# A change to a kernel

A Trainium2 kernel in Tile for eight cores. Each change is traced through the code before it is run; then its result is given, and at the end why.

## The inputs

From the reference program:

~~~python
kernel_name = 'mk_early_fusion_d1_tok_img1024_r4_02913f'
~~~

The reference program's inputs, by name, type and shape, before any split over the cores:

~~~text
x: bfloat16 [8, 256, 256, 3]
txt: bfloat16 [8, 128, 256]
L0_tok_ccm: bfloat16 [3, 3]
L0_tok_ccm_bias: bfloat16 [3]
L0_tok_shifts: bfloat16 [3, 16]
L0_tok_slopes: bfloat16 [3, 16]
L0_tok_conv_w: bfloat16 [3, 1]
L0_tok_conv_b: bfloat16 [1]
L0_attn_W_DKV: bfloat16 [256, 64]
L0_attn_W_UK: bfloat16 [64, 256]
L0_attn_W_UV: bfloat16 [64, 256]
L0_attn_W_UQ: bfloat16 [256, 256]
L0_attn_W_O: bfloat16 [256, 256]
L0_ffn_router_w: bfloat16 [256, 8]
L0_ffn_w1: bfloat16 [8, 256, 1024]
L0_ffn_w2: bfloat16 [8, 1024, 256]
L0_ffn_bias: bfloat16 [1, 1, 256]
~~~

## The kernel

This version passes the check below. Parts that the changes do not touch are left out, as marked.

~~~python
from contextlib import ExitStack
from concourse import bass, mybir
import concourse.tile as tile
from concourse.kernels.custom_comms.operand import get_peer_info
from concourse.libnrt import ArmIdentity
FP = mybir.dt.float32
BF = mybir.dt.bfloat16
HF = mybir.dt.float16
I32 = mybir.dt.int32
ALU = mybir.AluOpType
ACTF = mybir.ActivationFunctionType
AX = mybir.AxisListType
ET = mybir.EngineType
GROUPS = [list(range(8))]
NEG = -1.0e30
NB = 8
OW = 64
WARM = 9
def input_shard_spec():
    eight = ("core_a", "core_b", "hbm")
    return {
        "x": (eight, None, None, None),
        "txt": (eight, None, None),
    }
def kernel(tc, ins, outs):
    nc = tc.nc
    V, S, G, T = nc.vector, nc.scalar, nc.gpsimd, nc.tensor
    out = outs[0]
    with (
        tc.sbuf_pool(name="cst", bufs=1) as cst,
        ExitStack() as ctx,
        ExitStack() as fixed,
    ):
        fixed.enter_context(tc.manual_schedule(engines={ET.PE, ET.Activation, ET.DVE, ET.Pool}))
        NP = 48 + 48 + 9 + 3 + 3 + 1
        prb = cst.tile([128, NP + 256], BF, name="prb")
        off = {}
        o = 0
        for nm, n in (("L0_tok_shifts", 48), ("L0_tok_slopes", 48), ("L0_tok_ccm", 9),
                      ("L0_tok_ccm_bias", 3), ("L0_tok_conv_w", 3), ("L0_tok_conv_b", 1),
                      ("L0_ffn_bias", 256)):
            off[nm] = o
            o += n
        def load_param(eng, nm, n):
            ap = ins[nm]
            if len(ap.shape) > 1:
                ap = ap[tuple(slice(None) for _ in ap.shape)].flatten()
            else:
                ap = ap[:]
            eng.dma_start(out=prb[:, off[nm]:off[nm] + n], in_=ap.partition_broadcast(128))
        xt = cst.tile([128, 2, 768], BF, name="xt")
        load_param(nc.sync, "L0_tok_ccm", 9)
        load_param(nc.scalar, "L0_tok_ccm_bias", 3)
        load_param(nc.scalar, "L0_tok_shifts", 48)
        nc.sync.dma_start(
            out=xt[:], in_=ins["x"][0].rearrange("(h p) w c -> p h (w c)", p=128)
        )
        load_param(nc.scalar, "L0_tok_slopes", 48)
        load_param(nc.sync, "L0_tok_conv_w", 3)
        load_param(nc.sync, "L0_tok_conv_b", 1)
        txb = cst.tile([128, 256], BF, name="txb")
        nc.sync.dma_start(out=txb[:], in_=ins["txt"][0])
        wdkv = cst.tile([128, 2, 64], BF, name="wdkv")
        nc.sync.dma_start(out=wdkv[:], in_=ins["L0_attn_W_DKV"].rearrange("(k p) f -> p k f", p=128))
        wuk = cst.tile([128, 2, 256], BF, name="wuk")
        for half in range(2):
            nc.sync.dma_start(out=wuk[64 * half:64 * half + 64, 0, :], in_=ins["L0_attn_W_UK"][:, :])
            nc.sync.dma_start(out=wuk[64 * half:64 * half + 64, 1, :], in_=ins["L0_attn_W_UV"][:, :])
        wuq = cst.tile([128, 2, 256], BF, name="wuq")
        nc.sync.dma_start(out=wuq[:], in_=ins["L0_attn_W_UQ"].rearrange("(k p) f -> p k f", p=128))
        rw = cst.tile([128, 2, 8], BF, name="rw")
        nc.sync.dma_start(out=rw[:], in_=ins["L0_ffn_router_w"].rearrange("(k p) f -> p k f", p=128))
        load_param(nc.sync, "L0_ffn_bias", 256)
        w1 = cst.tile([128, 8, 2, 1024], BF, name="w1")
        w2 = cst.tile([128, 8, 8, 256], BF, name="w2")
        for e in range(8):
            nc.sync.dma_start(out=w1[:, e], in_=ins["L0_ffn_w1"][e].rearrange("(k p) f -> p k f", p=128))
            nc.sync.dma_start(out=w2[:, e], in_=ins["L0_ffn_w2"][e].rearrange("(k p) f -> p k f", p=128))
        w1x = cst.tile([128, 2, 1024], BF, name="w1x")
        w2x = cst.tile([128, 8, 256], BF, name="w2x")
        wo = cst.tile([128, 2, 256], BF, name="wo")
        nc.sync.dma_start(out=wo[:], in_=ins["L0_attn_W_O"].rearrange("(k p) f -> p k f", p=128))
        wrm = cst.tile([128, 512], BF, name="wrm")
        V.memset(wrm[:], 0.0)
        with tc.psum_pool(name="wps", bufs=1) as wpool:
            wps = wpool.tile([128, 512], FP, name="wps")
            for _ in range(WARM):
                T.matmul(wps[:], wrm[:, 0:128], wrm[:], start=True, stop=True)
        dd = cst.tile([128, 128], I32, name="dd")
        G.iota(dd[:], [[1, 128]], base=128, channel_multiplier=-1)
        pgi = cst.tile([128, 4], I32, name="pgi")
        G.iota(pgi[:], [[-32, 4]], base=0, channel_multiplier=1)
        ones = cst.tile([128, 128], BF, name="ones")
        G.memset(ones[:], 1.0)
        cm3 = cst.tile([128, 384], BF, name="cm3")
        G.memset(cm3[:], 0.0)
        G.affine_select(out=cm3[:], in_=cm3[:], pattern=[[-1, 384]],
                        compare_op=ALU.is_ge, fill=NEG, base=256, channel_multiplier=1)
        cmaskT = cst.tile([128, 2, 128], BF, name="cmaskT")
        G.memset(cmaskT[:], 0.0)
        G.affine_select(out=cmaskT[:], in_=cmaskT[:], pattern=[[0, 2], [1, 128]],
                        compare_op=ALU.is_ge, fill=NEG, base=0, channel_multiplier=-1)
        identf = cst.tile([128, 128], FP, name="identf")
        identh = cst.tile([128, 128], HF, name="identh")
        dm = cst.tile([128, 128], I32, name="dm")
        V.tensor_scalar(dm[:], dd[:], 31, None, op0=ALU.bitwise_and)
        rep = cst.tile([128, 128], BF, name="rep")
        V.tensor_scalar(rep[:], dm[:], 0.0, None, op0=ALU.is_equal)
        prm = cst.tile([128, NP], FP, name="prm")
        def P(nm, a, b):
            return prm[:, off[nm] + a:off[nm] + b]
        oc = off["L0_tok_ccm"]
        V.tensor_copy(prm[:, oc:oc + 9], prb[:, oc:oc + 9])
        rcd = cst.tile([128, 9, 128], BF, name="rcd")
        dcd = cst.tile([128, 9, 128], BF, name="dcd")
        def make_rcd(d):
            for c in range(3):
                k = c * 3 + d
                V.tensor_scalar(rcd[:, k, :], rep[:], P("L0_tok_ccm", k, k + 1), None, op0=ALU.mult)
        make_rcd(0)
        V.tensor_copy(prm[:, oc + 9:oc + 12], prb[:, oc + 9:oc + 12])
        ident = cst.tile([128, 128], BF, name="ident")
        V.tensor_scalar(ident[:], dd[:], 128.0, None, op0=ALU.is_equal)
        make_rcd(1)
        G.tensor_copy(identf[:], ident[:])
        G.tensor_tensor(dcd[:], ident[:].unsqueeze(1).to_broadcast([128, 9, 128]),
                        P("L0_tok_ccm", 0, 9).unsqueeze(2).to_broadcast([128, 9, 128]), op=ALU.mult)
        G.tensor_copy(identh[:], ident[:])
        ut = cst.tile([128, 128], BF, name="ut")
        G.memset(ut[:], 1.0)
        G.affine_select(out=ut[:], in_=ut[:], pattern=[[1, 128]],
                        compare_op=ALU.is_gt, fill=0.0, base=0, channel_multiplier=-1)
        io8 = cst.tile([128, 8], FP, name="io8")
        G.iota(io8[:], [[1, 8]], base=0, channel_multiplier=0, allow_small_or_imprecise_dtypes=True)
        io128 = cst.tile([128, 128], BF, name="io128")
        G.iota(io128[:], [[1, 128]], base=0, channel_multiplier=0, allow_small_or_imprecise_dtypes=True)
        lti = cst.tile([128, 64], FP, name="lti")
        G.iota(lti[:], [[-1, 8], [1, 8]], base=0, channel_multiplier=0, allow_small_or_imprecise_dtypes=True)
        lt = cst.tile([128, 64], FP, name="lt")
        nhalf = cst.tile([128, 3], FP, name="nhalf")
        V.memset(nhalf[:], -0.5)
        pga = cst.tile([128, 4], FP, name="pga")
        pgm = cst.tile([128, 4], FP, name="pgm")
        V.tensor_scalar(pga[:], pgi[:], 0.0, None, op0=ALU.is_ge)
        V.tensor_scalar(pgm[:], pgi[:], 32.0, None, op0=ALU.is_lt)
        V.tensor_tensor(pgm[:], pgm[:], pga[:], op=ALU.mult)
        rowone = cst.tile([128, 1], FP, name="rowone")
        V.tensor_scalar(rowone[:], dm[:, 16:17], 0.0, None, op0=ALU.is_equal)
        lowm = cst.tile([128, 1], FP, name="lowm")
        V.tensor_scalar(lowm[:], dm[:, 0:1], 16.0, None, op0=ALU.is_gt)
        V.scalar_tensor_tensor(lowm[:], dm[:, 0:1], 0.0, lowm[:], op0=ALU.is_equal, op1=ALU.add)
        V.tensor_copy(prm[:, 0:96], prb[:, 0:96])
        sel = cst.tile([128, 2, 12, 4], FP, name="sel")
        V.tensor_tensor(
            sel[:].rearrange("p a b c -> p (a b) c"),
            prm[:, 0:96].rearrange("p (a c) -> p a c", c=4),
            pgm[:].unsqueeze(1).to_broadcast([128, 24, 4]), op=ALU.mult)
        shsl = cst.tile([128, 2, 12], FP, name="shsl")
        V.tensor_reduce(shsl[:].rearrange("p a b -> p (a b)"),
                        sel[:].rearrange("p a b c -> p (a b) c"), axis=AX.X, op=ALU.add)
        sim = cst.tile([128, 12, 32], BF, name="sim")
        sin = cst.tile([128, 12, 32], HF, name="sin")
        V.tensor_copy(prm[:, oc + 12:NP], prb[:, oc + 12:NP])
        V.tensor_tensor(sim[:], rep[:, 0:32].unsqueeze(1).to_broadcast([128, 12, 32]),
                        shsl[:, 1, :].unsqueeze(2).to_broadcast([128, 12, 32]), op=ALU.mult)
        bcw = cst.tile([128, 3], FP, name="bcw")
        V.tensor_tensor(bcw[:], P("L0_tok_ccm_bias", 0, 3), P("L0_tok_conv_w", 0, 3), op=ALU.mult)
        coef = cst.tile([128, 12], FP, name="coef")
        V.tensor_tensor(coef[:], shsl[:, 0, :], shsl[:, 1, :], op=ALU.mult)
        V.tensor_tensor(coef[:].rearrange("p (d t) -> p d t", t=4),
                        coef[:].rearrange("p (d t) -> p d t", t=4),
                        P("L0_tok_conv_w", 0, 3).unsqueeze(2).to_broadcast([128, 3, 4]), op=ALU.mult)
        V.scalar_tensor_tensor(sin[:], rep[:, 0:32].unsqueeze(1).to_broadcast([128, 12, 32]), -1.0,
                               coef[:].unsqueeze(2).to_broadcast([128, 12, 32]),
                               op0=ALU.mult, op1=ALU.mult)
        h = cst.tile([128, 3, 256], FP, name="h")
        nhi = cst.tile([128, 1], FP, name="nhi")
        dlow = cst.tile([128, 128], HF, name="dlow")
        negh = cst.tile([128, 128], HF, name="negh")
        negi = cst.tile([128, 128], BF, name="negi")
        wq = cst.tile([128, 2, 16, 2, 16], BF, name="wq")
        wk_ = cst.tile([128, 16, 2, 16], BF, name="wk_")
        wd2 = cst.tile([128, 2, 2, 64], BF, name="wd2")
        for c in range(2):
            G.tensor_copy(wd2[:, :, c, :], wdkv[:])
            for k in range(2):
                G.tensor_copy(wq[:, k, :, c, :], wuq[:, k, :].rearrange("p (h d) -> p h d", d=16))
            G.tensor_copy(wk_[:, :, c, :], wuk[:, 0, :].rearrange("p (h d) -> p h d", d=16))
        va = cst.tile([128, 3, 16, 17], HF, name="va")
        mpad = cst.tile([128, 3, 4, 128], BF, name="mpad")
        G.memset(va[:], 1.0)
        G.memset(mpad[:], 0.0)
        edges = cst.tile([128, 3, NB], FP, name="edges")
        for k, e0 in enumerate((128, 128 + OW, 127)):
            G.iota(edges[:, k, :], [[OW, NB]], base=e0, channel_multiplier=0, allow_small_or_imprecise_dtypes=True)
        xv = xt[:].rearrange("p h (w c) -> p c h w", c=3)
        l1mv = cst.tile([128, 3, 4], FP, name="l1mv")
        xn = cst.tile([128, 3, 256], FP, name="xn")
        xh = cst.tile([128, 2, 384], HF, name="xh")
        xl = cst.tile([128, 2, 384], HF, name="xl")
        def keep_warm(tile_, n):
            for _ in range(n):
                T.matmul(tile_[:, 0:512], wrm[:, 0:128], wrm[:], start=True, stop=True)
        def ln_stats(src, mv, nm):
            st = cst.tile([128, 6], FP, name=nm)
            V.bn_stats(st[:], src)
            V.bn_aggr(mv[:, 0:2], st[:])
            V.tensor_scalar(mv[:, 2:3], mv[:, 1:2], 1e-5, None, op0=ALU.add)
            G.tensor_tensor(mv[:, 3:4], mv[:, 2:3], nhalf[:, 0:1], op=ALU.pow)
        def ln_apply(src, mv, dst):
            V.tensor_scalar(dst, src, mv[:, 0:1], mv[:, 3:4], op0=ALU.subtract, op1=ALU.mult)
        with (
            tc.sbuf_pool(name="tk", bufs=3) as tk,
            tc.psum_pool(name="pg", bufs=2) as pg,
            tc.psum_pool(name="pm_", bufs=2) as pm_,
            tc.psum_pool(name="pn", bufs=1) as pn,
        ):
            nps = pn.tile([128, 512], FP, name="nps")
            gbs, gss = {}, {}
            l1s2 = cst.tile([128, 6], FP, name="l1s2")
            def gpoint(d, ip):
                gp = pg.tile([128, 1024], FP, name="gp")
                for c in range(3):
                    for i2 in range(2):
                        i = 2 * ip + i2
                        T.matmul(gp[:, i2 * 512:(i2 + 1) * 512],
                                 rcd[32 * i:32 * i + 32, c * 3 + d, :],
                                 xv[32 * i:32 * i + 32, c],
                                 start=(c == 0), stop=(c == 2), tile_position=(32 * i, 0))
                gb = tk.tile([128, 1024], HF, name="gb", tag="gb", bufs=6)
                S.activation(gb[:], gp[:], ACTF.Identity, bias=P("L0_tok_ccm_bias", d, d + 1))
                gbs[d, ip] = gb
            def gplain(d):
                gd = pn.tile([128, 512], FP, name="gd")
                for c in range(3):
                    T.matmul(gd[:], dcd[:, c * 3 + d, :], xv[:, c], start=(c == 0), stop=(c == 2))
                gs_ = tk.tile([128, 512], FP, name="gs_", tag="gs_", bufs=3)
                S.activation(gs_[:], gd[:], ACTF.Identity, bias=bcw[:, d:d + 1], scale=P("L0_tok_conv_w", d, d + 1))
                gss[d] = gs_
            def shift(d, t):
                return shsl[:, 0, d * 4 + t:d * 4 + t + 1]
            rs = {}
            def mask(d, ip, t):
                r = tk.tile([128, 1024], BF, name="r", tag="r", bufs=10)
                V.tensor_scalar(r[:], gbs[d, ip][:], shift(d, t), None, op0=ALU.is_gt)
                rs[d, ip, t] = r
            def sums(d, t, mps):
                for dst, w, st, sp in ((mps, sim, t == 0, t == 3),
                                       (nps, sin, d == 0 and t == 0, d == 1 and t == 3)):
                    for i in range(4):
                        T.matmul(dst[32 * i:32 * i + 32, :], w[:, d * 4 + t, :],
                                 rs[d, i // 2, t][:, (i % 2) * 512:(i % 2 + 1) * 512],
                                 start=st, stop=sp, tile_position=(0, 32 * i))
            def masks_tile(t, tt, mn):
                rs_ = []
                for ip in range(2):
                    r = tk.tile([128, 2, 256], BF, name="r2", tag="r2", bufs=8)
                    V.tensor_scalar(r[:], gbs[2, ip][:].rearrange("p (i h w) -> p i h w", i=2, h=2)[:, :, tt, :],
                                    shift(2, t), None, op0=ALU.is_gt)
                    rs_.append(r)
                for o, w in ((0, sim), (256, sin)):
                    for i in range(4):
                        T.matmul(mn[32 * i:32 * i + 32, o:o + 256], w[:, 8 + t, :], rs_[i // 2][:, i % 2, :],
                                 start=(t == 0 and o == 0), stop=(t == 3 and o == 256), tile_position=(0, 32 * i))
            m0 = pm_.tile([128, 512], FP, name="mps", tag="mps")
            m1 = pm_.tile([128, 512], FP, name="mps", tag="mps")
            gpoint(0, 0)
            gpoint(0, 1)
            keep_warm(m0, 3)
            gpoint(1, 0)
            gplain(0)
            keep_warm(m0, 2)
            gpoint(1, 1)
            for t in range(4):
# ... lines 275 to 281 left out
                if t == 1:
                    S.copy(h[:, 2, :], txb[:])
                    gplain(1)
                if t == 2:
                    gpoint(2, 1)
            ms = tk.tile([128, 512], FP, name="ms", bufs=1)
            S.copy(ms[:], m0[:])
            V.tensor_scalar(nhi[:], lowm[:], -1.0, None, op0=ALU.add)
            V.tensor_scalar(lt[:], lti[:], 0.0, None, op0=ALU.is_lt)
            V.tensor_scalar(negi[:], ident[:], -1.0, None, op0=ALU.mult)
            V.tensor_scalar(negh[:], identh[:], -1.0, None, op0=ALU.mult)
            V.tensor_scalar(dlow[:], identh[:], lowm[:], None, op0=ALU.mult)
            mask(1, 0, 0)
            mask(1, 1, 0)
            sums(1, 0, m1)
            mask(1, 0, 1)
            mask(1, 1, 1)
            sums(1, 1, m1)
            gplain(2)
            V.bn_stats(l1s2[:], h[:, 2, :])
            mask(1, 0, 2)
            V.bn_aggr(l1mv[:, 2, 0:2], l1s2[:])
            mask(1, 1, 2)
            sums(1, 2, m1)
            V.tensor_scalar(l1mv[:, 2, 2:3], l1mv[:, 2, 1:2], 1e-5, None, op0=ALU.add)
            G.tensor_tensor(l1mv[:, 2, 3:4], l1mv[:, 2, 2:3], nhalf[:, 0:1], op=ALU.pow)
            mask(1, 0, 3)
            mask(1, 1, 3)
            sums(1, 3, m1)
            p0 = tk.tile([128, 512], FP, name="p0", bufs=1)
            G.tensor_tensor(p0[:], gss[0][:], ms[:], op=ALU.mult)
            nb = tk.tile([128, 512], FP, name="nb", bufs=1)
            S.activation(nb[:], nps[:], ACTF.Identity, bias=P("L0_tok_conv_b", 0, 1))
            n0 = pm_.tile([128, 512], FP, name="mps", tag="mps")
            for t in range(4):
                masks_tile(t, 0, n0)
            ln_apply(h[:, 2, :], l1mv[:, 2, :], xn[:, 2, :])
            p1 = tk.tile([128, 512], FP, name="p1", bufs=1)
            V.tensor_tensor(p1[:], gss[1][:], m1[:], op=ALU.mult)
            p01 = tk.tile([128, 512], FP, name="p01", bufs=1)
            for tt in range(2):
                c = slice(tt * 256, tt * 256 + 256)
                G.tensor_tensor(p0[:, c], p0[:, c], nb[:, c], op=ALU.add)
                G.tensor_tensor(p01[:, c], p0[:, c], p1[:, c], op=ALU.add)
            pd2 = [tk.tile([128, 256], FP, name="pd2_%d" % tt, bufs=1) for tt in range(2)]
            def finish(tt, mn):
                c = slice(tt * 256, tt * 256 + 256)
                V.tensor_tensor(pd2[tt][:], gss[2][:, c], mn[:, 0:256], op=ALU.mult)
                yield
                V.tensor_tensor(p01[:, c], mn[:, 256:512], p01[:, c], op=ALU.add)
                yield
                V.tensor_tensor(pd2[tt][:], pd2[tt][:], p01[:, c], op=ALU.add)
                yield
                V.tensor_scalar(h[:, tt, :], pd2[tt][:], 0.0, 1.0, op0=ALU.max, op1=ALU.min)
                yield
                mv = l1mv[:, tt, :]
                st = cst.tile([128, 6], FP, name="l1s%d" % tt)
                V.bn_stats(st[:], h[:, tt, :])
                yield
                V.bn_aggr(mv[:, 0:2], st[:])
                yield
                V.tensor_scalar(mv[:, 2:3], mv[:, 1:2], 1e-5, None, op0=ALU.add)
                G.tensor_tensor(mv[:, 3:4], mv[:, 2:3], nhalf[:, 0:1], op=ALU.pow)
                yield
            n1 = pm_.tile([128, 512], FP, name="mps", tag="mps")
            f0 = finish(0, n0)
            for t in range(4):
                masks_tile(t, 1, n1)
            f1 = finish(1, n1)
            for f in (f0, f0, f1, f0, f0, f0, f1, f0, f0, f1, f1, f1):
                next(f)
            ln_apply(h[:, 0, :], l1mv[:, 0, :], xn[:, 0, :])
            for _ in f1:
                pass
        wrk = ctx.enter_context(tc.sbuf_pool(name="wrk", bufs=2, reuse_waits="tile"))
        late = ctx.enter_context(tc.sbuf_pool(name="late", bufs=1, reuse_waits="tile"))
        rings = ExitStack()
        psp = rings.enter_context(tc.psum_pool(name="psp", bufs=3))
        psq = rings.enter_context(tc.psum_pool(name="psq", bufs=4))
        psb = rings.enter_context(tc.psum_pool(name="psb", bufs=1))
        def PB():
            return psp.tile([128, 512], FP, name="p", tag="p")
        def QB():
            return psq.tile([128, 512], FP, name="q", tag="q")
        def AB(dtype=FP):
            return psb.tile([128, 512 if dtype == FP else 1024], dtype, name="a", tag="a")
        cs = cst.tile([128, 384], HF, name="cs")
        q1 = cst.tile([128, 4, 384], HF, name="q1")
        k1 = cst.tile([128, 4, 384], HF, name="k1")
        k2 = cst.tile([128, 4, 384], HF, name="k2")
        qA = cst.tile([128, 4, 384], HF, name="qA")
        ctxn = cst.tile([128, 3, 256], HF, name="ctxn")
        ct2 = cmaskT[:].rearrange("p a b -> p (a b)")
        def spread_turn(t):
            tp = PB()
            for k in range(2):
                T.transpose(tp[:, k * 128:(k + 1) * 128], xn[:, t, k * 128:(k + 1) * 128], identf[:])
            return tp
        def spread_split(t, tp):
            c = slice(t * 128, (t + 1) * 128)
            tv = tp[:, 0:256].rearrange("p (k q) -> p k q", k=2)
            S.copy(xh[:, :, c], tv)
            V.tensor_tensor(xl[:, :, c], tv, xh[:, :, c], op=ALU.subtract)
        def spread(t, warm):
            if warm:
                keep_warm(PB(), warm)
            spread_split(t, spread_turn(t))
        def latent(pp, c0, c1):
            for n, xx in enumerate((xh, xl)):
                for k in range(2):
                    T.matmul(pp[:, c0:c1], wd2[:, k].rearrange("p c f -> p (c f)"), xx[:, k, c0:c1],
                             start=(k == 0 and n == 0), stop=(k == 1 and n == 1))
            S.copy(cs[:, c0:c1], pp[:, c0:c1])
            V.tensor_tensor(cs[64:128, c0:c1], pp[64:128, c0:c1], cs[64:128, c0:c1], op=ALU.subtract)
        def qmm(pp, g, c0, c1):
            for n, xx in enumerate((xh, xl)):
                for k in range(2):
                    T.matmul(pp[:, c0:c1], wq[:, k, 4 * g:4 * g + 4].rearrange("p h c d -> p (h c d)"),
                             xx[:, k, c0:c1], start=(k == 0 and n == 0), stop=(k == 1 and n == 1))
        def qsplit(pp, g, c0, c1):
            qn = wrk.tile([128, 384], HF, name="qn", tag="qn", bufs=3)
            S.activation(qn[:, c0:c1], pp[:, c0:c1], ACTF.Copy, scale=nhi[:])
            return qn
        def qadd(pp, qn, g, c0, c1):
            V.tensor_tensor(q1[:, g, c0:c1], pp[:, c0:c1], qn[:, c0:c1], op=ALU.add)
        def kproj(g, pk, c0, c1):
            T.matmul(pk[:, c0:c1], wk_[:, 4 * g:4 * g + 4].rearrange("p h c d -> p (h c d)"), cs[:, c0:c1],
                     start=True, stop=True)
            S.copy(k1[:, g, c0:c1], pk[:, c0:c1])
        def krest(g, pk):
            T.matmul(pk[:, 0:384], wk_[:, 4 * g:4 * g + 4].rearrange("p h c d -> p (h c d)"), cs[:],
                     start=True, stop=False)
            T.matmul(pk[:, 0:384], negh[:], k1[:, g, :], start=False, stop=True)
            S.activation(k2[:, g, :], pk[:, 0:384], ACTF.Identity, bias=rowone[:], scale=lowm[:])
        def vproj(t, n, pp):
            for i in range(n):
                T.matmul(pp[:, i * 256:(i + 1) * 256], cs[:, (t + i) * 128:(t + i + 1) * 128], wuk[:, 1, :],
                         start=(i == 0), stop=(i == n - 1))
            S.copy(va[:, t:t + n, :, 0:16], pp[:, 0:256 * n].rearrange("p (t h d) -> p t h d", t=n, d=16))
        def rows_(j):
            return slice(32 * j, 32 * j + 32), (32 * j, 0)
        def p1(g, jp, part):
            js = (2 * jp, 2 * jp + 1)
            us = [PB(), PB()]
            mms = []
            spans = ((0, 384, 2), (384, 128, 0)) if part == 0 else ((0, 256, 1),)
            for i, (o, w, qt) in enumerate(spans):
                for u, j in zip(us, js):
                    sl, tpos = rows_(j)
                    mms.append(lambda u=u, sl=sl, tpos=tpos, o=o, w=w, qt=qt, i=i: T.matmul(
                        u[:, o:o + w], q1[sl, g, qt * 128:(qt + 1) * 128], k1[sl, g, 0:w],
                        start=(i == 0), stop=(i == len(spans) - 1), tile_position=tpos))
            def rest():
                for u, j in zip(us, js):
                    for o, w, qt in spans:
                        scr = wrk.tile([128, 384], BF, name="scr", tag="scr", bufs=4)
                        c = 32 * j + 16
                        V.tensor_tensor_reduce(out=scr[:, 0:w], in0=u[:, o:o + w], in1=cm3[:, 384 - w:384],
                                               scale=1.0, scalar=-3.0e38, op0=ALU.add, op1=ALU.max,
                                               accum_out=mpad[:, qt, g, c:c + 1])
            return mms, rest
        def augment(g, warm=0):
            mt = AB()
            keep_warm(mt, warm)
            T.matmul(mt[:, 0:384], dlow[:], q1[:, g, :], start=True, stop=False)
            for t in range(3):
                T.matmul(mt[:, t * 128:(t + 1) * 128], mpad[:, t, g, :], negi[:], start=False, stop=(t == 2))
            return mt
        ops = ((k1, q1), (k2, qA))
        pts = [None] * 4
        def p2(g, jp, part, pool=QB):
            if pts[g] is None:
                pts[g] = wrk.tile([128, 4, 768], HF, name="pt", tag="pt", bufs=2)
            pt = pts[g]
            js = (2 * jp, 2 * jp + 1)
            us = [pool(), pool()]
            mms = []
            spans = ((128, 0, 0), (0, 256, 256)) if part == 0 else ((0, 128, 128),)
            for n, (kk, qq) in enumerate(ops):
                for i, (c0, ks, qs) in enumerate(spans):
                    for u, j in zip(us, js):
                        sl, tpos = rows_(j)
                        mms.append(lambda u=u, sl=sl, tpos=tpos, c0=c0, ks=ks, qs=qs, n=n, i=i, kk=kk, qq=qq: T.matmul(
                            u[:, c0:c0 + 384 - qs], kk[sl, g, ks:ks + 128], qq[sl, g, qs:384],
                            start=(n == 0 and i == 0), stop=False, tile_position=tpos))
            def rest():
                a, b = (0, 512) if part == 0 else (512, 768)
                for u, j in zip(us, js):
                    T.matmul(u[:, 0:b // 2 if part == 0 else 128], ident[:], ct2[:, 0:256 if part == 0 else 128],
                             start=False, stop=True)
                    S.activation(pt[:, j, a:b], u[:, 0:b - a], ACTF.Exp, scale=0.25)
            return mms, rest
        def beside(*blocks):
            lists = [list(b[0]) for b in blocks]
            while any(lists):
                for l in lists:
                    for _ in range(2):
                        if l:
                            l.pop(0)()
            for b in blocks:
                b[1]()
        blk = {(2, 2): 0, (0, 0): 128, (0, 1): 256, (0, 2): 384, (1, 1): 512, (1, 2): 640}
        cT = cst.tile([128, 2, 384], HF, name="cT")
        def context(g, warm, pool):
            pt = pts[g]
            cx = pool()
            keep_warm(cx, warm)
            cxv = cx[:, 0:204].rearrange("p (q j d) -> p q j d", q=3, d=17)
            for j in range(4):
                for qt in range(3):
                    for kt in range(qt + 1):
                        o = blk[(kt, qt)]
                        T.matmul(cxv[:, qt, j, :], pt[:, j, o:o + 128], va[:, kt, 4 * g + j, :],
                                 start=(kt == 0), stop=(kt == qt))
            rc = wrk.tile([128, 3, 4], FP, name="rc", tag="rc", bufs=2)
            V.reciprocal(rc[:], cxv[:, :, :, 16])
            V.tensor_tensor(ctxn[:, :, 64 * g:64 * g + 64].rearrange("p q (j d) -> p q j d", d=16),
                            cxv[:, :, :, 0:16], rc[:].unsqueeze(3).to_broadcast([128, 3, 4, 16]), op=ALU.mult)
        def turn_context(k):
            tp = AB(HF)
            for t in range(3):
                T.transpose(tp[:, t * 128:(t + 1) * 128], ctxn[:, t, k * 128:(k + 1) * 128], identh[:])
            S.copy(cT[:, k, :], tp[:, 0:384])
        ltc = cst.tile([128, 8], FP, name="ltc")
        G.tensor_copy(ltc[:], lt[:, bass.ds(G.partition_id() * 8, 8)])
        spread(2, 0)
        keep_warm(PB(), 7)
        tp0 = spread_turn(0)
        ln_apply(h[:, 1, :], l1mv[:, 1, :], xn[:, 1, :])
        spread_split(0, tp0)
        latent(AB(), 256, 384)
        qt2 = QB()
        qmm(qt2, 0, 256, 384)
        qn0 = qsplit(qt2, 0, 256, 384)
        spread(1, 1)
        latent(QB(), 0, 128)
        qt01 = QB()
        qmm(qt01, 0, 0, 128)
        latent(AB(), 128, 256)
        qadd(qt2, qn0, 0, 256, 384)
        kproj(0, PB(), 256, 384)
        qmm(qt01, 0, 128, 256)
        S.activation(qn0[:, 0:256], qt01[:, 0:256], ACTF.Copy, scale=nhi[:])
        kproj(0, PB(), 0, 128)
        keep_warm(PB(), 1)
        kproj(0, QB(), 128, 256)
        qadd(qt01, qn0, 0, 0, 256)
        pr = [None] * 4
        def qproj(g, pool):
            pq = pool()
            qmm(pq, g, 0, 384)
            pr[g] = pq, qsplit(pq, g, 0, 384)
        pk = [None] * 4
        def kfirst(g, pool):
            pk[g] = pool()
            kproj(g, pk[g], 0, 384)
        keep_warm(PB(), 2)
        beside(p1(0, 0, 0))
        qproj(1, QB)
        krest(0, QB())
        beside(p1(0, 0, 1))
        kfirst(1, QB)
        qadd(*pr[1], 1, 0, 384)
        beside(p1(0, 1, 0))
        qproj(2, QB)
        vproj(2, 1, AB())
        beside(p1(0, 1, 1))
        krest(1, pk[1])
        qadd(*pr[2], 2, 0, 384)
        beside(p1(1, 0, 0))
        mt = augment(0)
        S.copy(qA[:, 0, :], mt[:, 0:384])
        vproj(0, 2, QB())
        kfirst(2, QB)
        beside(p1(1, 0, 1))
        for g in range(4):
            for step in range(2):
                ng, njp = (g + 1, 1) if step == 0 else (g + 2, 0)
                blocks = [p2(g, step, 0)]
                if ng < 4:
                    blocks.append(p1(ng, njp, 0))
                beside(*blocks)
                if g == 3 and step == 0:
                    turn_context(0)
                if g == 0 and step == 0:
                    krest(2, pk[2])
                    qproj(3, AB)
                if g == 1 and step == 0:
                    krest(3, pk[3])
                if step == 1 and g < 3:
                    mt = augment(g + 1, (0, 1, 0)[g])
                    (V.tensor_copy if g == 2 else S.copy)(qA[:, g + 1, :], mt[:, 0:384])
                blocks = [p2(g, step, 1, QB if ng < 4 else PB)]
                if ng < 4:
                    blocks.append(p1(ng, njp, 1))
                beside(*blocks)
                if g == 0 and step == 0:
                    qadd(*pr[3], 3, 0, 384)
                if g == 0 and step == 1:
                    kfirst(3, AB)
                if g == 3 and step == 1:
                    context(2, 0, PB)
                if (g, step) in ((1, 1), (2, 0)):
                    context(g - 1, g - 1, AB)
                if g == 3 and step == 1:
                    keep_warm(PB(), 1)
        context(3, 0, AB)
        rings.close()
        ps = ctx.enter_context(tc.psum_pool(name="ps", bufs=6))
        pb = ctx.enter_context(tc.psum_pool(name="pb", bufs=2))
        def U():
            return ps.tile([128, 512], FP, name="u", tag="u")
        def B(dtype=FP):
            return pb.tile([128, 512 if dtype == FP else 1024], dtype, name="b", tag="b")
        h2 = cst.tile([128, 3, 256], FP, name="h2")
        x2 = cst.tile([128, 3, 256], HF, name="x2")
        x2T = cst.tile([128, 2, 384], HF, name="x2T")
        l2mv = cst.tile([128, 3, 4], FP, name="l2mv")
        lg = cst.tile([128, 3, 8], FP, name="lg")
        m8 = cst.tile([128, 3, 8], FP, name="m8")
        i8 = cst.tile([128, 3, 8], mybir.dt.uint32, name="i8")
        ixf = cst.tile([128, 3, 2], FP, name="ixf")
        mk = cst.tile([128, 3, 3, 8], BF, name="mk")
        aps = [U() for _ in range(3)]
        lp = U()
        for t in range(3):
            T.matmul(aps[t][:, 0:256], cT[:, 0, t * 128:(t + 1) * 128], wo[:, 0, :], start=True, stop=False)
        keep_warm(lp, 2)
        tp = B(HF)
        for t in range(3):
            T.transpose(tp[:, t * 128:(t + 1) * 128], ctxn[:, t, 128:256], identh[:])
        for t in range(3):
            S.copy(cT[:, 1, t * 128:(t + 1) * 128], tp[:, t * 128:(t + 1) * 128])
        keep_warm(lp, 1)
        for t in range(3):
            T.matmul(aps[t][:, 0:256], cT[:, 1, t * 128:(t + 1) * 128], wo[:, 1, :], start=False, stop=True)
        keep_warm(lp, 9)
        def second_norm(t):
            mv = l2mv[:, t, :]
            st = cst.tile([128, 6], FP, name="l2s%d" % t)
            V.tensor_tensor(h2[:, t, :], aps[t][:, 0:256], h[:, t, :], op=ALU.add)
            yield
            V.bn_stats(st[:], h2[:, t, :])
            yield
            V.bn_aggr(mv[:, 0:2], st[:])
            yield
            V.tensor_scalar(mv[:, 2:3], mv[:, 1:2], 1e-5, None, op0=ALU.add)
            G.tensor_tensor(mv[:, 3:4], mv[:, 2:3], nhalf[:, 0:1], op=ALU.pow)
            yield
        ln = [second_norm(t) for t in range(3)]
        for t in (0, 1, 0, 0, 2, 0, 1, 1, 2, 1, 2, 2):
            next(ln[t])
        for t in range(3):
            ln_apply(h2[:, t, :], l2mv[:, t, :], x2[:, t, :])
            tp = B(HF)
            for k in range(2):
                T.transpose(tp[:, k * 128:(k + 1) * 128], x2[:, t, k * 128:(k + 1) * 128], identh[:])
            S.copy(x2T[:, :, t * 128:(t + 1) * 128], tp[:, 0:256].rearrange("p (k q) -> p k q", k=2))
        for t in range(3):
            for k in range(2):
                T.matmul(lp[:, t * 8:t * 8 + 8], x2T[:, k, t * 128:(t + 1) * 128], rw[:, k, :],
                         start=(k == 0), stop=(k == 1))
        fw = U()
        keep_warm(fw, 6)
        V.tensor_copy(lg[:].rearrange("p t e -> p (t e)"), lp[:, 0:24])
        for t in range(3):
            V.max(m8[:, t, :], lg[:, t, :])
        gl = cst.tile([128, 3], FP, name="gl")
        ex = cst.tile([128, 3, 8], FP, name="ex")
        V.tensor_tensor(ex[:], m8[:], m8[:, :, 0:1].to_broadcast([128, 3, 8]), op=ALU.subtract)
        S.activation(ex[:], ex[:], ACTF.Exp)
        S.activation(gl[:], nhalf[:], ACTF.Gelu_apprx_tanh)
        for t in range(3):
            V.max_index(i8[:, t, :], m8[:, t, :], lg[:, t, :])
        V.tensor_copy(ixf[:], i8[:, :, 0:2])
        V.tensor_tensor(mk[:, :, 0:2, :], io8[:].unsqueeze(1).unsqueeze(1).to_broadcast([128, 3, 2, 8]),
                        ixf[:].unsqueeze(3).to_broadcast([128, 3, 2, 8]), op=ALU.is_equal)
        V.tensor_tensor(mk[:, :, 2, :], mk[:, :, 0, :], mk[:, :, 1, :], op=ALU.add)
# ... lines 660 to 666 left out
        for u in range(3):
            T.matmul(pf[:, 72:96], ones[:], mkv[:, u, :], start=(u == 0), stop=(u == 2))
        keep_warm(fw, 2)
        off_ = cst.tile([128, 3, 8], FP, name="off_")
        V.tensor_scalar(off_[:], mk[:, :, 2, :], -4096.0, 4096.0, op0=ALU.mult, op1=ALU.add)
        sl_ = cst.tile([128, 3, 8], FP, name="sl_")
        V.tensor_tensor(sl_[:], pfv[:, :, 16:24], off_[:], op=ALU.add)
        pfs = cst.tile([128, 96], FP, name="pfs")
# ... lines 675 to 678 left out
        call = cst.tile([128, 8, 16], FP, name="call")
# ... lines 680 to 683 left out
        gm = late.tile([128, 3, 9, 128], BF, name="gm")
        xs = late.tile([128, 2, 9, 128], HF, name="xs")
        gmT = late.tile([128, 9, 384], BF, name="gmT")
        ye = late.tile([128, 9, 256], BF, name="ye")
        def w1s(e, k, f):
            if isinstance(e, int) and e == 8:
                return w1x[:, k, f * 128:(f + 1) * 128]
            if isinstance(e, int):
                return w1[:, e, k, f * 128:(f + 1) * 128]
            return w1[:, bass.ds(e, 1), k, f * 128:(f + 1) * 128].rearrange("p o f -> p (o f)")
        def w2s(e, f):
            if isinstance(e, int) and e == 8:
                return w2x[:, f, :]
            if isinstance(e, int):
                return w2[:, e, f, :]
            return w2[:, bass.ds(e, 1), f, :].rearrange("p o f -> p (o f)")
        def width(e):
            return 128 if isinstance(e, int) and e < 8 else OW
        def hidden(e, xk, pt_):
            n = width(e)
            hT = wrk.tile([128, 1024], BF, name="hT", tag="hT")
            per = 512 // n
            for fh in range(8 // per):
                hp = pt_()
                for f2 in range(per):
                    for k in range(2):
                        T.matmul(hp[:, f2 * n:(f2 + 1) * n], w1s(e, k, per * fh + f2), xk(k),
                                 start=(k == 0), stop=(k == 1))
                S.activation(hT[:, fh * 512:(fh + 1) * 512], hp[:], ACTF.Gelu_apprx_tanh)
            return hT
        def select(e):
            for t in range(3):
                V.tensor_scalar(gm[:, t, e, :], io128[:], sl_[:, t, e:e + 1], None, op0=ALU.is_equal)
        def gather(e, n):
            xp = U()
            w = width(e)
            for k in range(2):
                for t in range(3):
                    T.matmul(xp[:, k * 256:k * 256 + n * w], x2[:, t, k * 128:(k + 1) * 128],
                             gm[:, t, e:e + n, 0:w].rearrange("p e s -> p (e s)"),
                             start=(t == 0), stop=(t == 2))
            S.copy(xs[:, :, e:e + n, 0:w].rearrange("p k e s -> p k (e s)"),
                   xp[:].rearrange("p (k s) -> p k s", k=2)[:, :, 0:n * w])
        gws = {}
        def weigh(e):
            w = width(e)
            gw = wrk.tile([128, 3, 128], BF, name="gw", tag="gw", bufs=6)
            for t in range(3):
                pos = posb[:, 0, t:t + 1] if e == 8 else sl_[:, t, e:e + 1]
                V.tensor_scalar(gw[:, t, 0:w], io128[:, 0:w], pos, wk[:, t, e:e + 1], op0=ALU.is_equal, op1=ALU.mult)
            gws[e] = gw
        def turn(e, n):
            tp = ps.tile([128, 1024], BF, name="u", tag="u")
            w = width(e)
            for i in range(n):
                for t in range(3):
                    T.transpose(tp[0:w, (3 * i + t) * 128:(3 * i + t + 1) * 128], gws[e + i][:, t, 0:w], ident[:])
            V.tensor_copy(gmT[0:w, e:e + n, :].rearrange("p e q -> p (e q)"), tp[0:w, 0:384 * n])
        def output(e, hT):
            yp = B()
            w = width(e)
            for f in range(8):
                T.matmul(yp[0:w, 0:256], hT[:, f * w:(f + 1) * w], w2s(e, f),
                         start=(f == 0), stop=(f == 7))
            S.copy(ye[0:w, e, :], yp[0:w, 0:256])
        def combine(e, first, last):
            w = width(e)
            for t in (2, 0, 1):
                T.matmul(acc[t // 2][:, (t % 2) * 256:(t % 2 + 1) * 256], gmT[0:w, e, t * 128:(t + 1) * 128],
                         ye[0:w, e, :], start=(first and t != 1), stop=(last and t != 0))
        for e in range(2):
            select(e)
# ... lines 756 to 758 left out
        h2b = cst.tile([128, 3, 256], FP, name="h2b")
        G.tensor_tensor(h2b[:], h2[:], prb[:, NP:NP + 256].unsqueeze(1).to_broadcast([128, 3, 256]), op=ALU.add)
        sm = cst.tile([128, 3], FP, name="sm")
        V.tensor_reduce(sm[:], ex[:], axis=AX.X, op=ALU.add)
        V.reciprocal(sm[:], sm[:])
        wg = cst.tile([128, 3, 2], FP, name="wg")
        V.tensor_tensor(wg[:], ex[:, :, 0:2], sm[:].unsqueeze(2).to_broadcast([128, 3, 2]), op=ALU.mult)
        hTs = {}
        def hid(e):
            hTs[e] = hidden(e, lambda k: xs[:, k, e, 0:width(e)], U)
        ovf = cst.tile([128, NB + 1], FP, name="ovf")
        ovi = cst.tile([128, NB + 1], I32, name="ovi")
        ovp = cst.tile([128, 3, 8], FP, name="ovp")
        ind = cst.tile([128, NB, 24], FP, name="ind")
        wb = cst.tile([128, NB, 24], FP, name="wb")
        posb = cst.tile([128, NB, 3], FP, name="posb")
        wov = cst.tile([128, NB, 3], FP, name="wov")
        wk = cst.tile([128, 3, 9], FP, name="wk")
        wk8 = cst.tile([128, 24], FP, name="wk8")
        def overflow_blocks():
            oe = cst.tile([128, 8], FP, name="oe")
# ... lines 780 to 784 left out
            o64 = cst.tile([128, 8, 8], FP, name="o64")
# ... lines 786 to 788 left out
            ob = cst.tile([128, 8], FP, name="ob")
            V.tensor_reduce(ob[:], o64[:], axis=AX.X, op=ALU.add)
            yield
            oend = cst.tile([128, 8], FP, name="oend")
            V.tensor_tensor(oend[:], ob[:], oe[:], op=ALU.add)
            yield
            bsel = cst.tile([128, NB, 8], FP, name="bsel")
            b2 = cst.tile([128, NB, 8], FP, name="b2")
# ... lines 797 to 817 left out
        def capacity():
            bs = cst.tile([128, 16, 8], FP, name="bs")
# ... lines 820 to 822 left out
            base = cst.tile([128, 16], FP, name="base")
            V.tensor_reduce(base[:], bs[:], axis=AX.X, op=ALU.add)
            yield
            gp_ = cst.tile([128, 3, 16], FP, name="gp_")
# ... lines 827 to 840 left out
            def edge(k):
                return edges[:, k, :].unsqueeze(2).to_broadcast([128, NB, 24])
# ... lines 843 to 867 left out
        def together(*gens):
            gens = list(gens)
            while gens:
                gens = [g for g in gens if next(g, gens) is not gens]
        def steps(gen, n):
            for _ in range(n):
                next(gen, None)
# ... lines 875 to 910 left out
        def overflow(b):
            eb = nc.values_load(ovi[0:1, b:b + 1], engines=[mybir.EngineType.PE], min_val=0, max_val=7)
            go = wrk.tile([128, 2, 3, OW], BF, name="go", tag="go", bufs=1)
# ... lines 914 to 922 left out
            xo = wrk.tile([128, 2 * OW], HF, name="xo", tag="xo", bufs=1)
# ... lines 924 to 928 left out
            goT = wrk.tile([128, 384], BF, name="goT", tag="goT", bufs=1)
# ... lines 930 to 934 left out
            yo = wrk.tile([128, 256], BF, name="yo", tag="yo", bufs=1)
            S.copy(yo[0:OW, :], yp[0:OW, 0:256])
            for t in range(3):
                co = B()
                T.matmul(co[:, 0:256], goT[0:OW, t * 128:(t + 1) * 128], yo[0:OW, :], start=True, stop=True)
                ca = wrk.tile([128, 256], FP, name="ca", tag="ca", bufs=1)
                S.copy(ca[:], co[:, 0:256])
                G.tensor_tensor(h2b[:, t, :], ca[:], h2b[:, t, :], op=ALU.add)
        nov = nc.values_load(ovi[0:1, NB:NB + 1], engines=[ET.PE, ET.Activation, ET.Pool], min_val=0, max_val=NB)
        with ExitStack() as ifs:
            for b in range(1, NB):
                ifs.enter_context(tc.If(nov > b))
                overflow(b)
        fin01 = cst.tile([128, 512], BF, name="fin01")
        fin2 = cst.tile([128, 256], BF, name="fin2")
# ... lines 950 to 952 left out
        every = late.tile([128, 8, 768], BF, name="every")
        place = {a.logical: a.pa for a in (ArmIdentity(k, n=128) for k in range(128))}
        def store(r, src, a, b):
            nc.sync.dma_start(out=out[r].rearrange("(t p) f -> p t f", p=128)[:, a:b],
                              in_=src.rearrange("p (t f) -> p t f", t=b - a))
# ... lines 958 to 975 left out
~~~

## The check

Each version is built for the chip and then run in the instruction-level simulator with its race detector on. The run must end, and the outputs must be finite and agree with the reference within bounds. A version can fail by a data race, a semaphore race, a deadlock, NaN or inf, wrong values, a read of memory that it has not written, or a refusal by the build. The simulator fills memory that was never written with NaN and refuses most reads of bytes that still belong to an earlier tile. Tile gives a tile its slot at its first write; tiles of one tag take their slots in the order in which the code first writes them, while other ready work may be reordered; a deadlock over slots is found when the kernel is built.

## Change 1, to the kernel above

~~~diff
--- before.py
+++ after.py
@@ -451,7 +451,7 @@
         pts = [None] * 4
         def p2(g, jp, part, pool=QB):
             if pts[g] is None:
-                pts[g] = wrk.tile([128, 4, 768], HF, name="pt", tag="pt", bufs=2)
+                pts[g] = wrk.tile([128, 4, 768], HF, name="pt", tag="pt", bufs=4)
             pt = pts[g]
             js = (2 * jp, 2 * jp + 1)
             us = [pool(), pool()]
@@ -561,8 +561,8 @@
                 if ng < 4:
                     blocks.append(p1(ng, njp, 0))
                 beside(*blocks)
-                if g == 3 and step == 0:
-                    turn_context(0)
+                if (g, step) == (3, 0):
+                    context(1, 0, PB)
                 if g == 0 and step == 0:
                     krest(2, pk[2])
                     qproj(3, AB)
@@ -581,8 +581,12 @@
                     kfirst(3, AB)
                 if g == 3 and step == 1:
                     context(2, 0, PB)
-                if (g, step) in ((1, 1), (2, 0)):
-                    context(g - 1, g - 1, AB)
+                if (g, step) == (2, 0):
+                    keep_warm(AB(), 1)
+                if (g, step) == (2, 1):
+                    context(0, 0, AB)
+                if (g, step) == (3, 0):
+                    turn_context(0)
                 if g == 3 and step == 1:
                     keep_warm(PB(), 1)
         context(3, 0, AB)
~~~

### Trace

1. Hunks in order.
 - `pt`, pool `wrk`, tag "pt": `bufs=2` becomes `bufs=4`. Shape [128, 4, 768] HF.
 - At (3, 0), between the two `beside` calls, `turn_context(0)` is replaced by `context(1, 0, PB)`, tag "p".
 - At the end of the step, `context(0, 0, AB)` and `context(1, 1, AB)` at (1,1) and (2,0) go. `keep_warm(AB(), 1)` is added at (2,0), `context(0, 0, AB)` at (2,1), and `turn_context(0)` at the end of (3,0). All use tag "a", one bank.

2. Which `pt` slots are live? `pts[g]` is created in `p2(g, 0, 0)` and first written by its Exp. With four slots, g = 0..3 each get their own. `context(0)` now reads `pts[0]` at (2,1), after `pts[2]` has been written, and `context(1)` reads `pts[1]` at (3,0), after `pts[3]` has begun. Two slots would have made `pts[2]` wait for a read placed after it; four remove that wait. The slot cycle closes with `bufs=4`.

3. Is `ctxn` complete before `turn_context(0)`? It transposes `ctxn[:, t, 0:128]`, which is written by g=0 (columns 0:64) and g=1 (64:128). `context(0)` ends at (2,1). `context(1)` comes before the second `beside` of (3,0), and the turn follows that `beside`. Both writes precede the read in code, and Tile supplies the Vector-to-Tensor wait. `cT[:, 0, ...]` is read only after `rings.close()`. Closed.

4. Can the single "a" bank jam? The sequence is: (1,1) `augment(2, 1)`, read by `S.copy`; (2,0) the warm tile, with no reader; (2,1) `augment(3, 0)`, read by `V.tensor_copy(qA[:, g + 1, :], ...)`; (2,1) `context(0)`, read by the reciprocal and multiply; (3,0) `turn_context(0)`, read by `S.copy`; then `context(3)`. Each tile's last reader is issued before the next tile's first write. The warm matmul has `start=True, stop=True` on zeros and is released after its write, so its missing reader leaves no wait unmet.

5. Does PB jam at (3,0)? Tag "p" has three slots. `context(1)` takes one and its readers are issued inside the call. Then `p2(3, 0, 1, PB)` takes two, because ng = 4. No `p1` runs at g = 3. At (3,1) the first `p2` uses QB, the second takes two PB tiles, then come `context(2)` and a warm tile. No cycle.

6. Are the accumulation groups in `cx` sound? For each (j, qt), kt runs 0..qt without another group opening in between, and columns are disjoint. By the Trainium skill's PSUM page, `first_mm` clears bits and not data, so finished sums survive. Operands `va` and `pts[1]` were written under those names by the memset, `vproj` and the Exp before (2,0). Closed.

7. Does the added SBUF fit? One `pt` slot is 4 × 768 × 2 = 6,144 bytes per partition, so growth is 12,288. Is there that much room?
 - `cst`, larger part: parameters and `xt`..`rw` 6,656; `w1`, `w2` 65,536; `w1x`, `w2x` 8,192; `wo`, `wrm` 2,048; `dd`..`prm` 4,048; `rcd`, `dcd` 4,608; `ident`..`lt` 1,312; `sel`, `shsl`, `sim`, `sin` 2,016; `h` 3,072; `dlow`, `negh`, `negi` 768; `wq`, `wk_`, `wd2` 3,584; `va`, `mpad` 4,704; `edges` 96; `xn`, `xh`, `xl` 6,144; `cs`, `q1`, `k1`, `k2`, `qA` 13,056; `ctxn`, `cT` 3,072; `h2`, `x2`, `x2T`, `h2b` 9,216. That is 138,128.
 - `cst`, remaining printed small tiles, with `ind`, `wb`, `call`, `pfs`, `bs`, `fin01`, `fin2`: about 7,344. `cst` is about 145,472.
 - `late`: `gm` 6,912, `xs` 4,608, `gmT` 6,912, `ye` 4,608, `every` 12,288, so 35,328.
 - `wrk` without `pt`: `qn` 2,304, `scr` 3,072, `rc` 96, `hT` 4,096, `gw` 4,608, `go` 768, `xo` 256, `goT` 768, `yo` 512, `ca` 1,024, so 17,504.
 - `tk` is closed before `wrk` opens and does not add.

8. Before: 145,472 + 35,328 + 17,504 + 12,288 = 210,592. The Trainium skill's SBUF page gives about 208 KiB usable on trn2 after the descriptor scratch, which is 212,992. The passing version fits with about 2,400 to spare for padding and tiles on omitted lines. After: 222,880, over by 9,888 before anything omitted is counted.

9. Can `wrk` lend the slots elsewhere? `wrk`, `late` and `cst` stay open together until `ctx` ends, and "pt" is its own tag with its own four slots. `reuse_waits="tile"` names waits, and the printed code shows no overlap between these open pools. Only an unreserved 16 KiB scratch would make it fit.

10. The reordering itself is sound in slots, banks and data. The fault met first is at build time: the SBUF pools should exceed the partition. The forecast is a refusal for lack of space; the remaining doubt is the exact limit.

Verdict before the run: the build refuses it (chance of passing: 24 in 100).

### Result

The version was refused by the build.

~~~text
ValueError: Not enough space for pool "late" with 34.5 kb per partition, max_allocated=0 in MemoryType.SB. There was 24.25 kb per partition left
Pool allocated at kernel.py:409
~~~

## Trying a fix

Step 8 found it: four `pt` slots add 12 KiB. The message gives pool `late` as 34.5 kb with 24.25 kb left, so 10.25 kb is missing. Three slots suffice, since `context(0)` ends before `pts[3]`; `xs` and `ye`, written after attention, can reuse them.

~~~diff
--- before.py
+++ after.py
@@ -452,5 +452,5 @@
         def p2(g, jp, part, pool=QB):
             if pts[g] is None:
-                pts[g] = wrk.tile([128, 4, 768], HF, name="pt", tag="pt", bufs=4)
+                pts[g] = wrk.tile([128, 4, 768], HF, name="pt", tag="pt", bufs=3)
             pt = pts[g]
             js = (2 * jp, 2 * jp + 1)
@@ -687,7 +687,7 @@
             cc.wait_inc(recv, 16, acquire=[call[:]])
         gm = late.tile([128, 3, 9, 128], BF, name="gm")
-        xs = late.tile([128, 2, 9, 128], HF, name="xs")
+        xs = wrk.tile([128, 2, 9, 128], HF, name="xs", tag="pt", bufs=3)
         gmT = late.tile([128, 9, 384], BF, name="gmT")
-        ye = late.tile([128, 9, 256], BF, name="ye")
+        ye = wrk.tile([128, 9, 256], BF, name="ye", tag="pt", bufs=3)
         def w1s(e, k, f):
             if isinstance(e, int) and e == 8:
~~~

Three slots leave 30.25 kb and moving two tiles of 4.5 kb cuts `late` to 25.5 kb, so 4.75 kb remains. `pts[3]` waits only for `context(0)`, already issued; `xs` and `ye` wait only for finished contexts, and both fit a 6,144-byte slot. The small risks are tiles of different shapes in one tag and a fault of the reordering that the space refusal hid. Chance of passing: 87 in 100.

The patched version passed the check.

The run confirms that the pools fit and that the reordered reads work with three "pt" slots; the patched version was not run on a chip. The patch cures the fault and keeps the reordering. It gives up the fourth slot and the separate space of `xs` and `ye`, whose first writes wait for earlier `pt` readers. For `late`, moving one would leave 0.25 kb. The printed lines also show `q1` and `k1` held in `cst` past attention.

## Why change 1 failed

The rule is that all SBUF pools open together must fit one partition; the build enforces it, as its message shows. `wrk` opens before `late` while `cst` is still open, so every slot added to "pt" comes out of the space for `late`. In the passing kernel the two slots protected it, with 1,792 bytes to spare for `late`.

On a chip. The build refuses this version, so no program exists and nothing reaches a chip.

The trace in hindsight. The forecast was right, for the right cause. Steps 7 and 8 decided it: the recounted sums, 35,328 for `late` and 17,504 for `wrk` without `pt`, stand. The trace gave an excess of 9,888; the message gives 10,496, and most of the 608 between them lies in what step 8 left to padding. The result settles the doubt of steps 9 and 10 about the exact limit: the total is refused. The reordering closed in steps 2 to 6 was not run in the refused version; the patched version keeps it with three slots.

To carry over. When a change raises `bufs` on a large tile, add up in bytes every pool open at the same time and compare the growth with the space that was left once the last of them was placed. Count also how many slots the new order of reads needs, since here three sufficed.
